# A change to a kernel

A Trainium2 kernel in raw Bass for eight cores. Each change is traced through the code before it is run; then its result is given, and at the end why.

## The inputs

The reference program's inputs, by name, type and shape, before any split over the cores:

~~~text
x: float32 [8, 112, 1024]
ctx_4096: float32 [8, 375, 1024]
L0_attn_W_in: float32 [4096, 1024]
L0_attn_conv_w: float32 [2048, 4]
L0_attn_conv_b: float32 [2048]
L0_attn_W_x: float32 [96, 2048]
L0_attn_W_dt: float32 [2048, 64]
L0_attn_b_dt: float32 [2048]
L0_attn_A_log: float32 [2048, 16]
L0_attn_D: float32 [2048]
L0_attn_W_out: float32 [1024, 2048]
L0_ffn_router_weight: float32 [64, 1024]
L0_ffn_router_bias: float32 [64]
L0_ffn_expert_bias: float32 [64, 1024]
~~~

## The kernel

This version passes the check below. Parts that the changes do not touch are left out, as marked.

~~~python
import concourse.bass as bass
from concourse import mybir
from contextlib import ExitStack
F32 = mybir.dt.float32
ALU = mybir.AluOpType
ACT = mybir.ActivationFunctionType
AX = mybir.AxisListType
NCORES = 8
L, H = 112, 1024
DI, NS, R, KC = 2048, 16, 64, 4
SK, E = 375, 64
P = 128
NI, NK = DI // P, H // P
HALF = H // 2
SSM = R + 2 * NS
SC = SK // 3
LN_EPS, RMS_EPS = 1e-5, 1e-6
LOG_EXP = "natural_log_exp_and_others"
GT = 4
NG = NI // GT
ST = 2
NU = 4
SUBS = NI // ST
UPS = NS // NU
UNITS = SUBS * UPS
# ... lines 26 to 56 stand in the diff
def decoder_layer(nc, x, ctx, ctx_t, w_in, w_out, w_x, w_dt, consts, means, w_router, b_router, e_bias, out):
    bc_rows = nc.dram_tensor("bc_rows", (2, NS * L), F32, kind="Internal").ap()
# ... lines 59 to 66 stand in the diff
        xn = sb("xn", [L, H])
        xnT = sb("xnT", [P, NK, L])
        xs = sb("xs", [P, NI, L])
        xd = sb("xd", [P, NI, L])
        wr = sb("wr", [P, SLOTS, NK * P])
        wx = sb("wx", [P, NI, SSM])
        wdt = sb("wdt", [R + 1, DI])
        cst = sb("cst", [P, NCONST])
        a_neg = sb("a_neg", [P, NI, NS])
        mean_w = sb("mean_w", [SSM, SSM])
        ident = sb("ident", [P, P])
        ssm = sb("ssm", [SSM, L])
        ssm_sq = sb("ssm_sq", [SSM, L])
        ssm_rs = sb("ssm_rs", [SSM, 2, L])
        ts = sb("ts", [R + 1, L])
        bc = sb("bc", [SSM, L])
        bc_all = sb("bc_all", [P, 2, NS, L])
# ... lines 84 to 95 stand in the diff
        rb = sb("rb", [P, E])
        eb = sb("eb", [E, H])
        ones = sb("ones", [P, 1])
        kmean = sb("kmean", [SC, 3])
        kmean_all = sb("kmean_all", [P, SK])
        logit = sb("logit", [L, E])
        eps = sb("eps", [P, 2])
        stats = sb("stats", [L, 3, 28])
        e_s = sb("e_s", [L, SK])
        eT = sb("eT", [SC, 3, L])
        sm = sb("sm", [L, 16])
        e_r = sb("e_r", [L, E])
        rest = sb("rest", [L, E])
        w_r = sb("w_r", [L, E])
        rT = sb("rT", [E, L])
        res = sb("res", [L, H])
        def const(name):
            at, n = CONST[name]
            return cst[:, at:at + n]
# ... lines 115 to 132 stand in the diff
        kT_in, kv_in, rw_in, eb_in = sem("kT_in"), sem("kv_in"), sem("rw_in"), sem("eb_in")
        w_used = sem("w_used")
        setup = sem("setup")
        ones_ready = sem("ones_ready")
        decay_zero = sem("decay_zero")
        stat = sem("stat")
        mv_ready, lv_ready, rs_ready, xn_ready = sem("mv_ready"), sem("lv_ready"), sem("rs_ready"), sem("xn_ready")
        xT_full = sem("xT_full")
# ... lines 141 to 153 stand in the diff
        out_done = sem("out_done")
        x1_ready, s_full, max_ready, e_ready, rec_ready = (sem(n) for n in ("x1_ready", "s_full", "max_ready", "e_ready", "rec_ready"))
        eT_full, eT_ready, pv_full, x2_ready = (sem(n) for n in ("eT_full", "eT_ready", "pv_full", "x2_ready"))
        l_full, rmax_ready, er_ready, top = (sem(n) for n in ("l_full", "rmax_ready", "er_ready", "top"))
        wr_ready, wT_full, wT_ready, wsum_ready = (sem(n) for n in ("wr_ready", "wT_full", "wT_ready", "wsum_ready"))
        kmean_ready, kmean_full, kmean_copied = sem("kmean_ready"), sem("kmean_full"), sem("kmean_copied")
        kT_centred, wsum_full, rw_centred = sem("kT_centred"), sem("wsum_full"), sem("rw_centred")
        last_hc, l_ready, esum_ready = sem("last_hc"), sem("l_ready"), sem("esum_ready")
# ... lines 162 to 169 stand in the diff
            return t[:, k * HALF:(k + 1) * HALF]
        def quarter(t, k):
            return t[:, k * QUARTER:(k + 1) * QUARTER]
        block = stack.enter_context(nc.Block())
        @block.sync
        def _(sp):
            def load_tile(n):
                kind, t = USES[n]
                src = {"x": w_in[t], "gate": w_in[(NI + t) % (2 * NI)], "out": w_out[t % NI]}[kind]
                if n >= SLOTS:
# ... lines 180 to 206 stand in the diff
            sp.dma_start(quarter(out, 3), quarter(res, 3)).then_inc(stored, 16)
            sp.wait_ge(stored, 48)
        @block.gpsimd
        def _(pool):
            pool.memset(ident[:, :], 0.0).then_inc(setup, 1)
            pool.memset(eps[:, 0:1], LN_EPS)
            pool.memset(eps[:, 1:2], RMS_EPS).then_inc(setup, 1)
# ... lines 214 to 220 stand in the diff
                d = dsk[:, tiles].unsqueeze(2).to_broadcast([P, GT, L])
                pool.tensor_tensor(xd[:, tiles, :], xs[:, tiles, :], d, ALU.mult).then_inc(xd_ready, 1)
            pool.wait_ge(const_in, 16)
            for g in range(NG):
                skip(g)
            pool.wait_ge(xd_ready, NG)
            for q in range(UNITS - 1):
                n0 = NU * (q % UPS)
                if q == 0:
                    pool.wait_ge(bc_copied, 2)
                elif q < UPS:
                    pool.wait_ge(bc_in[q - 1], 16)
                pool.wait_ge(scan_done, q + 1)
# ... lines 234 to 243 stand in the diff
                pool.tensor_tensor(kT[:, k, :], kT[:, k, :], kmean_all[:, :], ALU.add).then_inc(kT_centred, 1)
        @block.scalar
        def _(act):
            def norm_scale(k):
                act.wait_ge(mv_ready, k + 1)
                act.activation(stats[:, k, LOGV:LOGV + 1], stats[:, k, VAR:VAR + 1], ACT.Ln, bias=eps[0:L, 0:1]).then_inc(lv_ready, 1)
                act.wait_ge(lv_ready, k + 1)
                act.activation(stats[:, k, RSTD:RSTD + 1], stats[:, k, LOGV:LOGV + 1], ACT.Exp, scale=-0.5).then_inc(rs_ready, 1)
            def norm_columns(k):
                for p, (a, b) in enumerate(PIECES[k]):
# ... lines 254 to 265 left out
            def silu(i):
                act.wait_ge(conv_step, (KC - 1) * (i + 1))
                act.activation(xs[:, i, :], xs[:, i, :], ACT.Silu).then_inc(x_silu, 1)
            for i in range(NI):
                act.wait_ge(w_used, USE[("x", i)] + 1)
                act.activation(xs[:, i, :], XB[i % 4][:, 0:L], ACT.Identity, bias=cb[:, i:i + 1],
                               scale=cw[:, i, KC - 1:KC]).then_inc(conv_started, 1)
                if i:
                    silu(i - 1)
# ... lines 275 to 283 stand in the diff
            def soft_exp(p):
                act.wait_ge(z_abs, p + 1)
                act.activation(soft[:, 1, 0:dt_columns(p)], soft[:, 0, 0:dt_columns(p)], ACT.Exp, scale=-1.0).then_inc(z_exp, 1)
            def soft_log(p):
                act.wait_ge(z_exp, p + 1)
# ... lines 289 to 294 stand in the diff
            def gate_log(g):
                act.wait_ge(g_exp, g + 1)
                act.activation(gate[:, 1, :], gate[:, 0, :], ACT.Ln, bias=1.0).then_inc(g_log, 1)
            def gate_sigmoid(g):
                act.wait_ge(g_log, g + 1)
                if g:
                    act.wait_ge(sg_ready, g)
# ... lines 302 to 320 stand in the diff
            def y_rows(s):
# ... lines 322 to 358 stand in the diff
                if c:
                    act.wait_ge(kmean_ready, c)
# ... lines 361 to 380 stand in the diff
            act.dma_start(quarter(out, 2), quarter(res, 2)).then_inc(stored, 16)
        @block.tensor
        def _(pe):
            def turn(o, i, start=True, stop=True):
                k = i.shape[0]
                return pe.matmul(o, lhsT=i, rhs=ident[0:k, 0:k], start=start, stop=stop, is_transpose=True)
            def rows_turn(k, src, ready, p):
                pe.wait_ge(ready, p + 1)
                a, b = PIECES[k][p]
                for j in range(a, b):
                    last = turn(XNT[k][p][:, (j - a) * L:(j - a + 1) * L], src[:, j * P:(j + 1) * P])
# ... lines 392 to 396 left out
            def project(what, o, ks=range(NK)):
                w = weights(what) if ks[0] == 0 else wr[:, USE[what] % SLOTS, :]
                for k in ks:
                    last = pe.matmul(o, lhsT=w[:, k * P:(k + 1) * P], rhs=xnT[:, k, :], start=(k == 0), stop=(k == NK - 1))
                if ks[-1] == NK - 1:
                    last.then_inc(w_used, 1)
            def x_tile(i, ks=range(NK)):
                if i >= 4 and ks[0] == 0:
                    pe.wait_ge(conv_step, (KC - 1) * (i - 3))
# ... lines 406 to 472 stand in the diff
                if t < NI - ST and k == 1:
                    last.then_inc(w_used, 1)
            def router_sums():
                pe.wait_ge(rw_in, 32)
                for k in range(NK):
                    last = pe.matmul(OUT[1][:, 0:E], lhsT=ones[:, :].to_broadcast([P, P]), rhs=rw[:, k, :],
# ... lines 479 to 495 stand in the diff
                pe.wait_ge(xT_ready, p + 1)
                x_tile(0, range(a, b))
            for i in range(1, NI):
# ... lines 499 to 505 left out
            gate_tile(0, range(0, 5))
            for i in range(NI - 3, NI):
                ssm_tile(i)
            gate_tile(0, range(5, 8))
# ... lines 510 to 541 stand in the diff
            out_tile(NI - 3, [0])
            y_back(SUBS - 1)
            out_tile(NI - 3, [1])
            for t in (NI - 2, NI - 1):
                out_tile(t, [0])
            out_tile(NI - 2, [1])
            rows_turn(1, rows, x1_ready, 0)
            out_tile(NI - 1, [1])
            for p, (a, b) in enumerate(PIECES[1]):
# ... lines 551 to 557 stand in the diff
            router_sums()
            for c in range(3):
                pe.wait_ge(e_ready, min(c, 1) + 1)
                turn(ET[c][0:SC, 0:L], e_s[:, c * SC:(c + 1) * SC]).then_inc(eT_full, 1)
            for p, (at, n) in enumerate(((0, HALF), (HALF, QUARTER), (HALF + QUARTER, QUARTER))):
                for c in range(3):
# ... lines 564 to 566 left out
                    last = pe.matmul(PV[p][0:L, 0:n], lhsT=eT[:, c, :], rhs=kv[:, c, at:at + n],
                                     start=(c == 0), stop=(c == 2))
                last.then_inc(pv_full, 1)
            pe.wait_ge(rw_centred, 1)
            rows_turn(2, rows, x2_ready, 1)
            for p, (a, b) in enumerate(PIECES[2]):
                pe.wait_ge(xT_ready, BEFORE[2] + p + 1)
# ... lines 574 to 584 stand in the diff
                pe.matmul(MIX[p][0:L, 0:QUARTER], lhsT=rT[:, :], rhs=quarter(eb, p),
                          start=True, stop=True).then_inc(mix_full, 1)
        @block.vector
        def _(dve):
            def moments(k, p, columns):
                dve.bn_stats(stats[:, k, 6 * p:6 * p + 6], columns).then_inc(stat, 1)
            def norm_stats(k, pieces, total):
                dve.wait_ge(stat, total)
                dve.bn_aggr(stats[:, k, MEAN:VAR + 1], stats[:, k, 0:6 * pieces]).then_inc(mv_ready, 1)
# ... lines 594 to 600 left out
            for p in range(4):
                dve.tensor_scalar(quarter(xn, p), quarter(rows, p), stats[:, 0, MEAN:MEAN + 1], stats[:, 0, RSTD:RSTD + 1],
                                  ALU.subtract, ALU.mult).then_inc(xn_ready, 1)
            dve.wait_ge(a_exp, 1)
            dve.tensor_scalar(a_neg[:, :, :], a_neg[:, :, :], -1.0, None, ALU.mult).then_inc(a_ready, 1)
            dve.wait_ge(const_in, 16)
            for i in range(NI):
                dve.wait_ge(conv_started, i + 1)
                for back in range(1, KC):
                    if back > 1:
                        dve.wait_ge(conv_step, (KC - 1) * i + back - 1)
# ... lines 612 to 650 stand in the diff
                    dve.wait_ge(bc_in[q - 1], 16)
                if q >= DRIVES:
# ... lines 653 to 659 stand in the diff
                dve.wait_ge(decay_ready, q + 1)
                dve.wait_ge(drive_done, q + 1)
# ... lines 662 to 677 stand in the diff
                if q == UNITS - 1:
                    dve.wait_ge(scan_done, UNITS)
# ... lines 680 to 693 stand in the diff
                dve.tensor_tensor(half(rows, part), half(rows, part), OUT[part][0:L, :], ALU.add).then_inc(x1_ready, 1)
                dve.wait_ge(x1_ready, part + 1)
# ... lines 696 to 702 stand in the diff
            for c in range(3):
                dve.wait_ge(eT_full, c + 1)
                dve.tensor_copy(eT[:, c, :], ET[c][0:SC, 0:L]).then_inc(eT_ready, 1)
            dve.wait_ge(e_ready, 2)
            dve.tensor_tensor(sm[:, 1:2], sm[:, 10:11], sm[:, 11:12], ALU.add).then_inc(esum_ready, 1)
            dve.wait_ge(esum_ready, 1)
            dve.reciprocal(sm[:, 2:3], sm[:, 1:2]).then_inc(rec_ready, 1)
            dve.wait_ge(wsum_full, 1)
            dve.scalar_tensor_tensor(rw[:, :, :], OUT[1][:, 0:E].unsqueeze(1).to_broadcast([P, NK, E]), -1.0 / H, rw[:, :, :],
                                     ALU.mult, ALU.add).then_inc(rw_centred, 1)
            dve.wait_ge(rec_ready, 1)
            for p, (at, n) in enumerate(((0, HALF), (HALF, QUARTER), (HALF + QUARTER, QUARTER))):
                dve.wait_ge(pv_full, p + 1)
                dve.scalar_tensor_tensor(rows[:, at:at + n], PV[p][0:L, 0:n], sm[:, 2:3],
                                         rows[:, at:at + n], ALU.mult, ALU.add).then_inc(x2_ready, 1)
                dve.wait_ge(x2_ready, p + 1)
                for m in range(at // QUARTER, (at + n) // QUARTER):
                    moments(2, m, quarter(rows, m))
# ... lines 721 to 727 stand in the diff
            dve.wait_ge(top, 2)
            dve.tensor_scalar(sm[:, 3:4], sm[:, 8:9], -1.0, None, ALU.mult).then_inc(rmax_ready, 1)
            dve.match_replace(rest[:, :], sm[:, 8:16], logit[:, :], TAKEN).then_inc(top, 1)
            dve.wait_ge(top, 3)
            dve.wait_ge(er_ready, 1)
            dve.scalar_tensor_tensor(w_r[:, :], rest[:, :], TAKEN, e_r[:, :], ALU.is_equal, ALU.mult).then_inc(wr_ready, 1)
            dve.reciprocal(sm[:, 5:6], sm[:, 4:5]).then_inc(top, 1)
            dve.wait_ge(wr_ready, 1)
            dve.reduce_sum(sm[:, 7:8], w_r[:, :], AX.X).then_inc(wsum_ready, 1)
# ... lines 737 to 749 left out
def kernel(**inputs):
# ... lines 751 to 770 left out
    ctx_t = a["ctx_4096"].reshape(NCORES, SK, NK, P).transpose(0, 3, 2, 1)
# ... lines 772 to 775 left out
    args = [nc.dram_tensor(k, in_maps[0][k].shape, F32, kind="ExternalInput").ap() for k in order]
    args.append(nc.dram_tensor("out", (L, H), F32, kind="ExternalOutput").ap())
# ... lines 778 to 780 left out
~~~

## The check

Each version is built for the chip and then run in the instruction-level simulator with its race detector on. The run must end, and the outputs must be finite and agree with the reference within bounds. A version can fail by a data race, a semaphore race, a deadlock, NaN or inf, wrong values, a read of memory that it has not written, or a refusal by the build. The simulator fills memory that was never written with NaN and refuses most reads of bytes that still belong to an earlier tile.

## Change 1, to the kernel above

~~~diff
--- before.py
+++ after.py
@@ -26,31 +26,30 @@
 UPG = UNITS // NG
 W = GT * L
 LAG = 2
-DECAYS, DRIVES, STATES = 3, 3, 4
+DECAYS, DRIVES, STATES = 2, 3, 4
 SLOTS = 11
-GATE_AT = list(range(2 * GT)) + [11, 15, 19, 20]
-OUT_AT = [UPS * s + 8 + i for s in range(SUBS - 2) for i in range(ST)]
-JOBS = {}
-for _t, _u in enumerate(GATE_AT):
-    JOBS.setdefault(_u, []).append(("gate", GT + _t))
-for _t, _u in enumerate(OUT_AT):
-    JOBS.setdefault(_u, []).append(("out", _t))
-JOBS[UNITS] = [("out", t) for t in range(NI - 2 * ST, NI)]
-USES = [("x", t) for t in range(NI)] + [("gate", t) for t in range(GT)] + [j for u in sorted(JOBS) for j in JOBS[u]]
+USES = [("x", t) for t in range(NI)] + [("gate", t) for t in range(NI)] + [("out", t) for t in range(NI)]
 USE = {what: n for n, what in enumerate(USES)}
-AHEAD = NI + 2 * GT
+CONTEXT_AT = 2 * NI
 SSM_FROM = 6
 PIECES = [[(0, 2), (2, 4), (4, 6), (6, 8)], [(0, 4), (4, 8)], [(0, 4), (4, 6), (6, 8)]]
 BEFORE = [sum(len(p) for p in PIECES[:k]) for k in range(len(PIECES))]
 QUARTER = H // 4
 MEAN, VAR, LOGV, RSTD = range(24, 28)
-XD_POOL = [1, 2, 3, 4]
 TAKEN = -3.4028234663852886e38
 WARM = 5
-GATE_ACT = {1: 0, 5: 1, 9: 2, 21: 3}
-GATE_DVE = {3: 0, 7: 1, 11: 2, 23: 3}
-DT_PE, DT_ACT, DT_DVE = 2, 3, 5
-DT_PARTS = [(0, ST), (ST, GT)] + [(GT * g, GT * (g + 1)) for g in range(1, NG)]
+DT_PARTS = [(0, 2), (2, 4), (4, 8), (12, 16), (8, 12)]
+EARLY = 3
+GATE_TILES = {2: [4], 3: [5], 4: [6], 5: [7], 7: [8], 8: [9], 9: [10, 11], 11: [12], 12: [13], 13: [14], 14: [15]}
+DT_PE = {0: 1, 4: 2, 8: 3, 12: 4}
+OUT_TILES = {**{17 + t: t for t in range(NI - 4)}, 31: NI - 4}
+SOFT_ACT = {0: 1, 4: 2, 8: 3, 12: 4}
+LOG_ACT = {0: 1, 5: 2, 9: 3, 13: 4}
+COPY_ACT = {2: 1, 6: 2, 10: 3, 14: 4}
+STEP_DVE = {1: 1, 6: 2, 10: 3, 14: 4}
+DRIVE_DVE = {1: 1, 7: 2, 10: 3, 15: 4}
+GATE_ACT = {2: 0, 6: 1, 10: 2, 15: 3}
+GATE_DVE = {3: 0, 8: 1, 11: 2, 16: 3}
 CONST = {"conv_w": (0, NI * KC), "conv_b": (NI * KC, NI), "a_log": (NI * (KC + 1), NI * NS),
          "d_skip": (NI * (KC + 1 + NS), NI)}
 NCONST = NI * (KC + 2 + NS)
@@ -59,8 +58,8 @@
     with ExitStack() as stack:
         def sb(name, shape):
             return stack.enter_context(nc.sbuf_tensor(name, shape, F32))
-        def bank(name):
-            return stack.enter_context(nc.psum_tensor(name, [P, 512], F32))
+        def bank(name, banks=1):
+            return stack.enter_context(nc.psum_tensor(name, [P, 512 * banks], F32))
         def sem(name):
             return stack.enter_context(nc.semaphore(name))
         rows = sb("rows", [L, H])
@@ -84,12 +83,12 @@
         soft = sb("soft", [P, 3, W])
         gate = sb("gate", [P, 3, W])
         sg = sb("sg", [P, NI, L])
-        u = sb("u", [P, 2, GT, L])
-        decay = sb("decay", [P, DECAYS, NU, ST, L])
+        dt = sb("dt", [P, NI, L])
+        u_last = sb("u_last", [P, W])
         drv = sb("drv", [P, DRIVES, NU, ST, L])
         h = sb("h", [P, STATES, NU, ST, L])
         y_t = sb("y_t", [L, 2, ST * P])
-        v = sb("v", [P, 2, ST, L])
+        v = sb("v", [P, NI, L])
         kT = sb("kT", [P, NK, SK])
         kv = sb("kv", [SC, 3, H])
         rw = sb("rw", [P, NK, E])
@@ -115,18 +114,22 @@
         cw = const("conv_w").rearrange("p (i k) -> p i k", i=NI)
         cb = const("conv_b")
         dsk = const("d_skip")
-        Z = [bank("z0"), bank("z1")]
-        GB = bank("gate_bank")
-        Y = [bank("y0"), bank("y1")]
-        YT = bank("y_turned")
-        OUT = [bank("out0"), bank("out1")]
-        XB = [GB, OUT[1], YT, Y[1]]
-        XNT = [(Z[0], Z[1], OUT[0], Y[0]), (GB, YT), (GB, YT, Y[0])]
-        ET = (Z[0], GB, YT)
-        PV = (Y[0], Y[1], OUT[0])
-        MIX = (OUT[0], OUT[1], GB, YT)
-        DT_BANK = (Z[0], YT, Z[1], Z[0], Z[1])
-        GATE_BANK = [OUT[0], OUT[1], GB, GB]
+        D = [bank("decay0", 2), bank("decay1", 2)]
+        U, YB = bank("u"), bank("y")
+        M = [bank("shared0"), bank("shared1")]
+        DA, DB = [d[:, 0:512] for d in D], [d[:, 512:1024] for d in D]
+        decay = [d[:, 0:NU * ST * L].rearrange("p (n i t) -> p n i t", n=NU, i=ST) for d in D]
+        u = U[:, 0:W].rearrange("p (j t) -> p j t", j=GT)
+        Y, YT = YB[0:L, 0:ST * P], YB[:, ST * P:ST * (P + L)]
+        OUT = M
+        XB = [DA[0], DB[0], DA[1], DB[1]]
+        XNT = [(M[0], M[1], U, YB), (DA[1], DB[1]), (DA[1], DB[1], YB)]
+        KMEAN, SCORE, TURNED = DA[0], DB[0], DA[0]
+        ET = (DA[0], DA[1], DB[1])
+        PV = (YB, U, M[0])
+        MIX = (M[0], M[1], DA[1], DB[1])
+        DT_BANK = (M[0], M[0], M[1], M[0], M[1])
+        GATE_BANK = (M[1], M[0], M[1], M[0])
         x_in = [sem("x_in0"), sem("x_in1")]
         const_in, wx_in, wdt_in, mean_in = sem("const_in"), sem("wx_in"), sem("wdt_in"), sem("mean_in")
         w_in_sem = [sem(f"w_in{s}") for s in range(SLOTS)]
@@ -141,13 +144,13 @@
         xT_ready = sem("xT_ready")
         a_exp, a_ready = sem("a_exp"), sem("a_ready")
         conv_started, conv_step, x_silu = sem("conv_started"), sem("conv_step"), sem("x_silu")
-        xd_ready, xd_added = sem("xd_ready"), sem("xd_added")
+        xd_ready = sem("xd_ready")
         ssm_full, ssm_copied, sq_ready, mean_full = sem("ssm_full"), sem("ssm_copied"), sem("sq_ready"), sem("mean_full")
         ms_log, ms_rs, ts_ready, bc_ready = sem("ms_log"), sem("ms_rs"), sem("ts_ready"), sem("bc_ready")
         bc_full, bc_copied, bc_stored = sem("bc_full"), sem("bc_copied"), sem("bc_stored")
         bc_in = [sem(f"bc_in{c}") for c in range(1, UPS)]
         z_full, z_abs, z_exp, z_log = sem("z_full"), sem("z_abs"), sem("z_exp"), sem("z_log")
-        dt_ready, u_ready = sem("dt_ready"), sem("u_ready")
+        dt_ready, dt_copied, u_ready, u_moved = sem("dt_ready"), sem("dt_copied"), sem("u_ready"), sem("u_moved")
         g_exp, g_log, g_sig, sg_ready = sem("g_exp"), sem("g_log"), sem("g_sig"), sem("sg_ready")
         decay_ready, drive_done, scan_done, hc_done = sem("decay_ready"), sem("drive_done"), sem("scan_done"), sem("hc_done")
         summed, y_out, y_turned, v_ready = sem("summed"), sem("y_out"), sem("y_turned"), sem("v_ready")
@@ -162,8 +165,9 @@
         mix_full, res_ready, stored = (sem(n) for n in ("mix_full", "res_ready", "stored"))
         x3_ready = [sem("x3_ready0"), sem("x3_ready1")]
         def dt_part(tile):
-            part = [first <= tile < end for first, end in DT_PARTS].index(True)
-            return part, (tile - DT_PARTS[part][0]) * L
+            return [first <= tile < end for first, end in DT_PARTS].index(True)
+        def part_tiles(part):
+            return slice(*DT_PARTS[part])
         def dt_columns(part):
             return (DT_PARTS[part][1] - DT_PARTS[part][0]) * L
         def half(t, k):
@@ -180,27 +184,18 @@
                     sp.wait_ge(w_used, n - SLOTS + 1)
                 sp.dma_start(wr[:, n % SLOTS, :], src).then_inc(w_in_sem[n % SLOTS], 16)
             sp.dma_start(half(rows, 0), half(x, 0)).then_inc(x_in[0], 16)
-            def broadcast():
-                sp.wait_ge(bc_ready, 1)
-                sp.dma_start(bc_rows.rearrange("s (n t) -> (s n) t", n=NS), bc[R:SSM, :]).then_inc(bc_stored, 16)
-                sp.wait_ge(bc_stored, 16)
-                for c in range(1, UPS):
-                    part = bc_rows[:, c * NU * L:(c + 1) * NU * L]
-                    sp.dma_start(bc_all[:, :, c * NU:(c + 1) * NU, :].rearrange("p s n t -> p s (n t)"),
-                                 part.partition_broadcast(P)).then_inc(bc_in[c - 1], 16)
             for n in range(len(USES)):
-                if n == AHEAD:
-                    broadcast()
                 load_tile(n)
                 if n == SSM_FROM:
                     sp.dma_start(wx[:, :, :], w_x).then_inc(wx_in, 16)
                 if n == 11:
                     sp.dma_start(wdt[:, :], w_dt).then_inc(wdt_in, 16)
-            sp.dma_start(kv[:, :, :], ctx.rearrange("(c p) n -> p c n", p=SC)).then_inc(kv_in, 16)
-            sp.dma_start(kT[:, :, :], ctx_t).then_inc(kT_in, 16)
-            sp.dma_start(rw[:, :, :], w_router).then_inc(rw_in, 16)
-            sp.dma_start(rb[:, :], b_router[0, :].partition_broadcast(P)).then_inc(rw_in, 16)
-            sp.dma_start(eb[:, :], e_bias).then_inc(eb_in, 16)
+                if n == CONTEXT_AT:
+                    sp.dma_start(kv[:, :, :], ctx.rearrange("(c p) n -> p c n", p=SC)).then_inc(kv_in, 16)
+                    sp.dma_start(kT[:, :, :], ctx_t).then_inc(kT_in, 16)
+                    sp.dma_start(rw[:, :, :], w_router).then_inc(rw_in, 16)
+                    sp.dma_start(rb[:, :], b_router[0, :].partition_broadcast(P)).then_inc(rw_in, 16)
+                    sp.dma_start(eb[:, :], e_bias).then_inc(eb_in, 16)
             sp.wait_ge(res_ready, 2)
             sp.dma_start(half(out, 0), half(res, 0)).then_inc(stored, 16)
             sp.wait_ge(res_ready, 4)
@@ -214,7 +209,6 @@
             pool.wait_ge(setup, 2)
             pool.affine_select(out=ident[:, :], in_=ident[:, :], compare_op=ALU.not_equal, fill=1.0, base=0,
                                pattern=[[-1, P]], channel_multiplier=1).then_inc(setup, 1)
-            pool.memset(decay[:, :, :, :, 0:1].rearrange("p s n i t -> p (s n i) t"), 0.0).then_inc(decay_zero, 1)
             def skip(g):
                 pool.wait_ge(x_silu, GT * (g + 1))
                 tiles = slice(GT * g, GT * (g + 1))
@@ -234,10 +228,6 @@
                 c_n = bc_all[:, 1, n0:n0 + NU, :].unsqueeze(2).to_broadcast([P, NU, ST, L])
                 hc = h[:, q % STATES, :, :, :]
                 pool.tensor_tensor(hc, hc, c_n, ALU.mult).then_inc(hc_done, 1)
-                if q % UPS == 0 and q // UPS in XD_POOL:
-                    pool.wait_ge(hc_done, q + 1)
-                    first = h[:, q % STATES, 0, :, :]
-                    pool.tensor_tensor(first, first, xd[:, ST * (q // UPS):ST * (q // UPS + 1), :], ALU.add).then_inc(xd_added, 1)
             pool.wait_ge(kT_in, 16)
             pool.wait_ge(kmean_copied, 1)
             for k in range(NK):
@@ -275,9 +265,11 @@
             silu(NI - 1)
             act.preload_act_table_set(LOG_EXP)
             act.wait_ge(mean_full, 1)
-            act.activation(ssm_rs[:, 0, :], YT[0:SSM, 0:L], ACT.Ln, bias=eps[0:SSM, 1:2]).then_inc(ms_log, 1)
+            act.activation(ssm_rs[:, 0, :], M[0][0:SSM, 0:L], ACT.Ln, bias=eps[0:SSM, 1:2]).then_inc(ms_log, 1)
             act.wait_ge(ms_log, 1)
             act.activation(ssm_rs[:, 1, :], ssm_rs[:, 0, :], ACT.Exp, scale=-0.5).then_inc(ms_rs, 1)
+            act.wait_ge(bc_ready, 1)
+            act.dma_start(bc_rows.rearrange("s (n t) -> (s n) t", n=NS), bc[R:SSM, :]).then_inc(bc_stored, 16)
             def soft_abs(p):
                 act.wait_ge(z_full, p + 1)
                 act.activation(soft[:, 0, 0:dt_columns(p)], DT_BANK[p][:, 0:dt_columns(p)], ACT.Abs).then_inc(z_abs, 1)
@@ -289,6 +281,10 @@
                 if p:
                     act.wait_ge(dt_ready, p)
                 act.activation(soft[:, 2, 0:dt_columns(p)], soft[:, 1, 0:dt_columns(p)], ACT.Ln, bias=1.0).then_inc(z_log, 1)
+            def dt_copy(p):
+                act.wait_ge(*((u_ready, p + 1) if p in (1, EARLY) else (dt_ready, p + 1)))
+                act.copy(dt[:, part_tiles(p), :].rearrange("p i t -> p (i t)"),
+                         DT_BANK[p][:, 0:dt_columns(p)]).then_inc(dt_copied, 1)
             def gate_exp(g):
                 act.wait_ge(w_used, USE[("gate", GT * g + GT - 1)] + 1)
                 act.activation(gate[:, 0, :], GATE_BANK[g][:, 0:W], ACT.Exp, scale=-1.0).then_inc(g_exp, 1)
@@ -302,19 +298,18 @@
                 act.activation(gate[:, 2, :], gate[:, 1, :], ACT.Exp, scale=-1.0).then_inc(g_sig, 1)
             def bc_copy(s):
                 act.wait_ge(bc_full, s + 1)
-                act.copy(bc_all[:, s, 0:NU, :].rearrange("p n t -> p (n t)"),
-                         (Z[1], OUT[1])[s][:, 0:NU * L]).then_inc(bc_copied, 1)
+                act.copy(bc_all[:, s, 0:NU, :].rearrange("p n t -> p (n t)"), YB[:, 0:NU * L]).then_inc(bc_copied, 1)
             def decays(q, parts):
                 sub, n0 = q // UPS, NU * (q % UPS)
                 for part in parts:
                     n, i = part // ST, part % ST
                     tile = ST * sub + i
-                    p, at = dt_part(tile)
                     if part == 0:
-                        act.wait_ge(u_ready, p + 1)
+                        p = dt_part(tile)
+                        act.wait_ge(*((dt_copied, p) if p else (dt_ready, 1)))
                         if q >= DECAYS:
                             act.wait_ge(scan_done, q - DECAYS + 1)
-                    ins = act.activation(decay[:, q % DECAYS, n, i, 1:L], DT_BANK[p][:, at + 1:at + L], ACT.Exp,
+                    ins = act.activation(decay[q % DECAYS][:, n, i, 1:L], dt[:, tile, 1:L], ACT.Exp,
                                          scale=a_neg[:, tile, n0 + n:n0 + n + 1])
                     if part == NU * ST - 1:
                         ins.then_inc(decay_ready, 1)
@@ -322,37 +317,39 @@
                 act.wait_ge(summed, UPS * (s + 1))
                 if s >= 2:
                     act.wait_ge(y_turned, s - 1)
-                act.copy(y_t[:, s % 2, :], Y[s % 2][0:L, 0:ST * P]).then_inc(y_out, 1)
+                act.copy(y_t[:, s % 2, :], Y).then_inc(y_out, 1)
             soft_abs(0)
             soft_exp(0)
             soft_log(0)
-            for s in range(2):
-                bc_copy(s)
-            act.wait_ge(decay_zero, 1)
+            bc_copy(0)
+            act.wait_ge(decay_zero, 2)
             act.wait_ge(a_ready, 1)
-            decays(0, range(NU * ST))
+            decays(0, range(NU * ST // 2))
+            act.wait_ge(bc_stored, 16)
+            for c in range(1, UPS):
+                part = bc_rows[:, c * NU * L:(c + 1) * NU * L]
+                act.dma_start(bc_all[:, :, c * NU:(c + 1) * NU, :].rearrange("p s n t -> p s (n t)"),
+                              part.partition_broadcast(P)).then_inc(bc_in[c - 1], 16)
+            decays(0, range(NU * ST // 2, NU * ST))
+            bc_copy(1)
             for q in range(UNITS):
                 if q < UNITS - 1:
                     decays(q + 1, range(NU * ST // 2))
+                if q in COPY_ACT:
+                    dt_copy(COPY_ACT[q])
+                if q % UPS == 1 and q >= UPS:
+                    y_rows(q // UPS - 1)
+                if q in SOFT_ACT:
+                    soft_abs(SOFT_ACT[q])
+                    soft_exp(SOFT_ACT[q])
+                if q < UNITS - 1:
+                    decays(q + 1, range(NU * ST // 2, NU * ST))
+                if q in LOG_ACT:
+                    soft_log(LOG_ACT[q])
                 if q in GATE_ACT:
                     gate_exp(GATE_ACT[q])
-                if q - 1 in GATE_ACT:
-                    gate_log(GATE_ACT[q - 1])
-                if q % UPS == 2 and q >= UPS:
-                    y_rows(q // UPS - 1)
-                if q % UPG == DT_ACT and q // UPG < NG - 1:
-                    soft_abs(q // UPG + 2)
-                    soft_exp(q // UPG + 2)
-                if q < UNITS - 1:
-                    decays(q + 1, range(NU * ST // 2, NU * ST))
-                if q == 0:
-                    soft_abs(1)
-                    soft_exp(1)
-                    soft_log(1)
-                if q - 1 in GATE_ACT:
-                    gate_sigmoid(GATE_ACT[q - 1])
-                if q % UPG == DT_ACT + 1 and q // UPG < NG - 1:
-                    soft_log(q // UPG + 2)
+                    gate_log(GATE_ACT[q])
+                    gate_sigmoid(GATE_ACT[q])
             act.wait_ge(kv_in, 16)
             act.wait_ge(dt_ready, len(DT_PARTS))
             for c in range(3):
@@ -361,20 +358,20 @@
                 act.activation(soft[0:SC, :, :].rearrange("p s t -> p (s t)")[:, 0:H], kv[:, c, :], ACT.Identity,
                                scale=-1.0 / H, accum_out=kmean[:, c:c + 1]).then_inc(kmean_ready, 1)
             act.wait_ge(kmean_full, 1)
-            act.copy(kmean_all[:, :], Z[0][:, 0:SK]).then_inc(kmean_copied, 1)
+            act.copy(kmean_all[:, :], KMEAN[:, 0:SK]).then_inc(kmean_copied, 1)
             y_rows(SUBS - 1)
             norm_columns(1)
             norm_scale(1)
             act.wait_ge(max_ready, 1)
             for n, (a, b) in enumerate(((0, SC), (SC, SK))):
-                act.activation(e_s[:, a:b], Z[1][0:L, a:b], ACT.Exp, bias=sm[:, 0:1],
+                act.activation(e_s[:, a:b], SCORE[0:L, a:b], ACT.Exp, bias=sm[:, 0:1],
                                scale=stats[:, 1, RSTD:RSTD + 1], accum_out=sm[:, 10 + n:11 + n]).then_inc(e_ready, 1)
             norm_columns(2)
             norm_scale(2)
             act.wait_ge(rmax_ready, 1)
             act.activation(e_r[:, :], logit[:, :], ACT.Exp, bias=sm[:, 3:4], accum_out=sm[:, 4:5]).then_inc(er_ready, 1)
             act.wait_ge(wT_full, 1)
-            act.copy(rT[:, :], Z[0][0:E, 0:L]).then_inc(wT_ready, 1)
+            act.copy(rT[:, :], TURNED[0:E, 0:L]).then_inc(wT_ready, 1)
             act.wait_ge(wsum_ready, 4)
             act.activation(half(xn, 1), half(rows, 1), ACT.Identity, bias=sm[:, 9:10], scale=sm[:, 8:9]).then_inc(x3_ready[1], 1)
             act.wait_ge(res_ready, 3)
@@ -406,67 +403,69 @@
                 project(("x", i), XB[i % 4][:, 0:L], ks)
             def ssm_tile(i):
                 pe.wait_ge(x_silu, i + 1)
-                last = pe.matmul(Y[0][0:SSM, 0:L], lhsT=wx[:, i, :], rhs=xs[:, i, :], start=(i == 0), stop=(i == NI - 1))
+                last = pe.matmul(YB[0:SSM, 0:L], lhsT=wx[:, i, :], rhs=xs[:, i, :], start=(i == 0), stop=(i == NI - 1))
                 if i == NI - 1:
                     last.then_inc(ssm_full, 1)
             def gate_tile(t, ks=range(NK)):
                 g, j = t // GT, t % GT
-                if g == 1 and j == 0 and ks[0] == 0:
-                    pe.wait_ge(bc_copied, 2)
-                if g == 3 and j == 0 and ks[0] == 0:
-                    pe.wait_ge(sg_ready, 3)
+                if j == 0 and ks[0] == 0:
+                    if g == 1:
+                        pe.wait_ge(u_ready, 2)
+                        pe.wait_ge(dt_copied, 1)
+                    if g == 2:
+                        pe.wait_ge(u_ready, 3)
+                        pe.wait_ge(dt_copied, 2)
+                    if g == 3:
+                        pe.wait_ge(u_ready, EARLY + 1)
+                        pe.wait_ge(dt_copied, EARLY)
                 project(("gate", t), GATE_BANK[g][:, j * L:(j + 1) * L], ks)
             def dt_tiles(p):
-                if p >= 3:
-                    pe.wait_ge(decay_ready, UPG * (p - 2))
-                    pe.wait_ge(u_ready, p - 1)
-                for t in range(*DT_PARTS[p]):
-                    at = dt_part(t)[1]
-                    last = pe.matmul(DT_BANK[p][:, at:at + L], lhsT=wdt[:, t * P:(t + 1) * P], rhs=ts[:, :],
+                if p == 1:
+                    pe.wait_ge(dt_ready, 1)
+                if p >= 2:
+                    pe.wait_ge(sg_ready, p - 1)
+                for j, t in enumerate(range(*DT_PARTS[p])):
+                    last = pe.matmul(DT_BANK[p][:, j * L:(j + 1) * L], lhsT=wdt[:, t * P:(t + 1) * P], rhs=ts[:, :],
                                      start=True, stop=True)
                 last.then_inc(z_full, 1)
             def broadcast(s):
+                if s:
+                    pe.wait_ge(bc_copied, s)
                 for n in range(NU):
                     pick = ident[R:SSM, R + s * NS + n:R + s * NS + n + 1].to_broadcast([2 * NS, P])
-                    last = pe.matmul((Z[1], OUT[1])[s][:, n * L:(n + 1) * L], lhsT=pick, rhs=bc[R:SSM, :],
+                    last = pe.matmul(YB[:, n * L:(n + 1) * L], lhsT=pick, rhs=bc[R:SSM, :],
                                      start=True, stop=True)
                 last.then_inc(bc_full, 1)
             def sum_states(q):
                 sub = q // UPS
-                o = Y[sub % 2]
+                if q == 0:
+                    pe.wait_ge(bc_copied, 2)
                 if q % UPS == 0:
-                    if sub >= 2:
-                        pe.wait_ge(y_out, sub - 1)
-                    if sub in XD_POOL:
-                        pe.wait_ge(xd_added, XD_POOL.index(sub) + 1)
-                    else:
-                        pe.wait_ge(xd_ready, sub // 2 + 1)
-                        for i in range(ST):
-                            turn(o[0:L, i * P:(i + 1) * P], xd[:, ST * sub + i, :], start=(i == 0), stop=False)
+                    if sub:
+                        pe.wait_ge(v_ready, sub)
+                    pe.wait_ge(xd_ready, sub // 2 + 1)
+                    for i in range(ST):
+                        turn(Y[:, i * P:(i + 1) * P], xd[:, ST * sub + i, :], start=(i == 0), stop=False)
                 pe.wait_ge(*((hc_done, q + 1) if q < UNITS - 1 else (last_hc, 1)))
                 for n in range(NU):
                     for i in range(ST):
                         end = q % UPS == UPS - 1 and n == NU - 1 and i == ST - 1
-                        begin = q % UPS == 0 and n == 0 and i == 0 and sub in XD_POOL
-                        last = turn(o[0:L, i * P:(i + 1) * P], h[:, q % STATES, n, i, :], start=begin, stop=end)
+                        last = turn(Y[:, i * P:(i + 1) * P], h[:, q % STATES, n, i, :], start=False, stop=end)
                 last.then_inc(summed, 1)
             def y_back(s):
                 pe.wait_ge(y_out, s + 1)
-                if s == 0:
-                    pe.wait_ge(decay_ready, UPG)
-                if s:
-                    pe.wait_ge(v_ready, s)
                 for i in range(ST):
                     last = turn(YT[:, i * L:(i + 1) * L], y_t[:, s % 2, i * P:(i + 1) * P])
                 last.then_inc(y_turned, 1)
             def out_tile(t, parts=range(2)):
-                s, i = t // ST, t % ST
                 if t == 0:
-                    pe.wait_ge(sg_ready, 2)
+                    pe.wait_ge(sg_ready, NG)
+                    pe.wait_ge(u_ready, len(DT_PARTS))
+                    pe.wait_ge(dt_copied, len(DT_PARTS) - 1)
                 w = weights(("out", t))
-                pe.wait_ge(v_ready, s + 1)
+                pe.wait_ge(v_ready, t // ST + 1)
                 for k in parts:
-                    last = pe.matmul(OUT[k][0:L, :], lhsT=v[:, s % 2, i, :], rhs=w[:, k * HALF:(k + 1) * HALF],
+                    last = pe.matmul(OUT[k][0:L, :], lhsT=v[:, t, :], rhs=w[:, k * HALF:(k + 1) * HALF],
                                      start=(t == 0), stop=(t == NI - 1))
                     if t == NI - 1:
                         last.then_inc(out_done, 1)
@@ -479,17 +478,16 @@
                                      start=(k == 0), stop=(k == NK - 1))
                 last.then_inc(wsum_full, 1)
             def context_means():
-                pe.wait_ge(u_ready, NG)
-                pe.wait_ge(decay_ready, UPG * (NG - 1))
+                pe.wait_ge(scan_done, UNITS - 1)
                 pe.wait_ge(kmean_ready, 3)
                 for c in range(3):
-                    last = turn(Z[0][:, c * SC:(c + 1) * SC], kmean[:, c:c + 1].to_broadcast([SC, P]))
+                    last = turn(KMEAN[:, c * SC:(c + 1) * SC], kmean[:, c:c + 1].to_broadcast([SC, P]))
                 last.then_inc(kmean_full, 1)
             def keep_warm(count, o):
                 for _ in range(count):
                     pe.matmul(o[:, 0:P], lhsT=ident[:, :], rhs=ident[:, :], start=True, stop=True)
             pe.wait_ge(setup, 3)
-            keep_warm(10, Y[0])
+            keep_warm(10, YB)
             for p in range(len(PIECES[0])):
                 rows_turn(0, xn, xn_ready, p)
             for p, (a, b) in enumerate(PIECES[0]):
@@ -510,32 +508,34 @@
             gate_tile(1, range(0, 2))
             pe.wait_ge(mean_in, 16)
             pe.wait_ge(sq_ready, 1)
-            pe.matmul(YT[0:SSM, 0:L], lhsT=mean_w[:, :], rhs=ssm_sq[:, :], start=True, stop=True).then_inc(mean_full, 1)
+            pe.matmul(M[0][0:SSM, 0:L], lhsT=mean_w[:, :], rhs=ssm_sq[:, :], start=True, stop=True).then_inc(mean_full, 1)
             gate_tile(1, range(2, 7))
             pe.wait_ge(wdt_in, 16)
             pe.wait_ge(ones_ready, 2)
             pe.wait_ge(ts_ready, 1)
-            for p in range(2):
-                dt_tiles(p)
+            dt_tiles(0)
             pe.wait_ge(bc_ready, 1)
-            for s in range(2):
-                broadcast(s)
+            broadcast(0)
             gate_tile(1, range(7, 8))
-            gate_tile(2)
-            gate_tile(3)
-            for q in range(UNITS + 1):
-                if q % UPS == 3 and q // UPS >= 1:
+            gate_tile(2, range(0, 6))
+            broadcast(1)
+            gate_tile(2, range(6, 8))
+            for q in range(UNITS):
+                if q in DT_PE:
+                    dt_tiles(DT_PE[q])
+                if q == 0:
+                    gate_tile(3)
+                first = q >= UPS and q % UPS == 2
+                if q >= LAG and not first:
+                    sum_states(q - LAG)
+                for t in GATE_TILES.get(q, []):
+                    gate_tile(t)
+                if q in OUT_TILES:
+                    out_tile(OUT_TILES[q])
+                if q % UPS == 1 and q >= UPS:
                     y_back(q // UPS - 1)
-                if q % UPG == DT_PE and q // UPG < NG - 1:
-                    if q // UPG == 0:
-                        pe.wait_ge(bc_copied, 2)
-                    dt_tiles(q // UPG + 2)
-                if q >= LAG and q < UNITS:
+                if first:
                     sum_states(q - LAG)
-                for kind, t in JOBS.get(q, []):
-                    if q < UNITS:
-                        (gate_tile if kind == "gate" else out_tile)(t)
-            out_tile(NI - 4)
             sum_states(UNITS - 2)
             context_means()
             sum_states(UNITS - 1)
@@ -551,7 +551,7 @@
                 pe.wait_ge(xT_ready, BEFORE[1] + p + 1)
                 for k in range(a, b):
                     pe.wait_ge(kT_centred, k + 1)
-                    last = pe.matmul(Z[1][0:L, 0:SK], lhsT=xnT[:, k, :], rhs=kT[:, k, :], start=(k == 0), stop=(k == NK - 1))
+                    last = pe.matmul(SCORE[0:L, 0:SK], lhsT=xnT[:, k, :], rhs=kT[:, k, :], start=(k == 0), stop=(k == NK - 1))
                     if k == 1:
                         rows_turn(1, rows, x1_ready, 1)
             last.then_inc(s_full, 1)
@@ -574,11 +574,11 @@
                 for k in range(a, b):
                     if k == 2:
                         rows_turn(2, rows, x2_ready, 2)
-                    last = pe.matmul(Z[1][0:L, 0:E], lhsT=xnT[:, k, :], rhs=rw[:, k, :], start=(k == 0), stop=(k == NK - 1))
+                    last = pe.matmul(SCORE[0:L, 0:E], lhsT=xnT[:, k, :], rhs=rw[:, k, :], start=(k == 0), stop=(k == NK - 1))
             last.then_inc(l_full, 1)
-            keep_warm(WARM, Y[0])
+            keep_warm(WARM, YB)
             pe.wait_ge(wr_ready, 1)
-            turn(Z[0][0:E, 0:L], w_r[:, :]).then_inc(wT_full, 1)
+            turn(TURNED[0:E, 0:L], w_r[:, :]).then_inc(wT_full, 1)
             pe.wait_ge(wT_ready, 1)
             pe.wait_ge(eb_in, 16)
             for p in range(4):
@@ -612,39 +612,48 @@
                     dve.scalar_tensor_tensor(xs[:, i, back:L], XB[i % 4][:, 0:L - back],
                                              cw[:, i, KC - 1 - back:KC - back], xs[:, i, back:L],
                                              ALU.mult, ALU.add).then_inc(conv_step, 1)
+            dve.wait_ge(conv_step, (KC - 1) * NI)
+            for s in range(DECAYS):
+                dve.memset(decay[s][:, :, :, 0:1].rearrange("p n i t -> p (n i) t"), 0.0).then_inc(decay_zero, 1)
             dve.wait_ge(ssm_full, 1)
-            dve.tensor_copy(ssm[:, :], Y[0][0:SSM, 0:L]).then_inc(ssm_copied, 1)
+            dve.tensor_copy(ssm[:, :], YB[0:SSM, 0:L]).then_inc(ssm_copied, 1)
             dve.wait_ge(ssm_copied, 1)
             dve.tensor_tensor(ssm_sq[:, :], ssm[:, :], ssm[:, :], ALU.mult).then_inc(sq_ready, 1)
             dve.wait_ge(ms_rs, 1)
             dve.tensor_tensor(ts[0:R, :], ssm[0:R, :], ssm_rs[0:R, 1, :], ALU.mult).then_inc(ts_ready, 1)
             dve.tensor_tensor(bc[R:SSM, :], ssm[R:SSM, :], ssm_rs[R:SSM, 1, :], ALU.mult).then_inc(bc_ready, 1)
             def step_sizes(p):
+                z = DT_BANK[p][:, 0:dt_columns(p)]
+                o = z if p else dt[:, part_tiles(p), :].rearrange("p i t -> p (i t)")
+                dve.wait_ge(z_log, p + 1)
+                dve.scalar_tensor_tensor(o, z, 0.0, soft[:, 2, 0:dt_columns(p)], ALU.max, ALU.add).then_inc(dt_ready, 1)
+            def drive_inputs(p):
                 first, end = DT_PARTS[p]
-                g, j = first // GT, first % GT
-                z = DT_BANK[p][:, 0:dt_columns(p)]
-                dve.wait_ge(z_log, p + 1)
-                dve.scalar_tensor_tensor(z, z, 0.0, soft[:, 2, 0:dt_columns(p)], ALU.max, ALU.add).then_inc(dt_ready, 1)
-                dve.wait_ge(dt_ready, p + 1)
-                if g >= 2:
-                    dve.wait_ge(drive_done, UPG * (g - 1))
-                dve.tensor_tensor(u[:, g % 2, j:j + end - first, :].rearrange("p i t -> p (i t)"), z,
-                                  xs[:, first:end, :].rearrange("p i t -> p (i t)"), ALU.mult).then_inc(u_ready, 1)
+                j = first % GT
+                z = DT_BANK[p][:, 0:dt_columns(p)] if p else dt[:, part_tiles(p), :].rearrange("p i t -> p (i t)")
+                o = u_last[:, :] if p == EARLY else U[:, j * L:(j + end - first) * L]
+                dve.wait_ge(*((dt_ready, p + 1) if p in (0, 1, EARLY) else (dt_copied, p)))
+                if p != EARLY and first // GT:
+                    dve.wait_ge(drive_done, UPG * (first // GT))
+                dve.tensor_tensor(o, z, xs[:, first:end, :].rearrange("p i t -> p (i t)"), ALU.mult).then_inc(u_ready, 1)
+            def move_early():
+                dve.wait_ge(u_ready, EARLY + 1)
+                dve.wait_ge(drive_done, UPG * (NG - 1))
+                dve.tensor_copy(U[:, 0:W], u_last[:, :]).then_inc(u_moved, 1)
             def silu_gate(g):
                 dve.wait_ge(g_sig, g + 1)
                 dve.tensor_tensor(sg[:, GT * g:GT * (g + 1), :].rearrange("p i t -> p (i t)"), GATE_BANK[g][:, 0:W],
                                   gate[:, 2, :], ALU.mult).then_inc(sg_ready, 1)
             def gated(s):
                 dve.wait_ge(y_turned, s + 1)
-                if s >= 2:
-                    dve.wait_ge(w_used, USE[("out", ST * (s - 2) + ST - 1)] + 1)
                 dve.wait_ge(sg_ready, s // 2 + 1)
-                dve.tensor_tensor(v[:, s % 2, :, :].rearrange("p i t -> p (i t)"), YT[:, 0:ST * L],
+                dve.tensor_tensor(v[:, ST * s:ST * (s + 1), :].rearrange("p i t -> p (i t)"), YT,
                                   sg[:, ST * s:ST * (s + 1), :].rearrange("p i t -> p (i t)"),
                                   ALU.mult).then_inc(v_ready, 1)
             def drive(q):
-                g, sub, n0 = q // UPG, q // UPS, NU * (q % UPS)
-                dve.wait_ge(u_ready, dt_part(ST * sub)[0] + 1)
+                sub, n0 = q // UPS, NU * (q % UPS)
+                p = dt_part(ST * sub)
+                dve.wait_ge(*((u_moved, 1) if p == EARLY else (u_ready, p + 1)))
                 if q == 0:
                     dve.wait_ge(bc_copied, 1)
                 elif q < UPS:
@@ -653,7 +662,7 @@
                     dve.wait_ge(scan_done, q - DRIVES + 1)
                 i0 = ST * (sub % 2)
                 dve.tensor_tensor(drv[:, q % DRIVES, :, :, :],
-                                  u[:, g % 2, i0:i0 + ST, :].unsqueeze(1).to_broadcast([P, NU, ST, L]),
+                                  u[:, i0:i0 + ST, :].unsqueeze(1).to_broadcast([P, NU, ST, L]),
                                   bc_all[:, 0, n0:n0 + NU, :].unsqueeze(2).to_broadcast([P, NU, ST, L]),
                                   ALU.mult).then_inc(drive_done, 1)
             def scan(q):
@@ -662,16 +671,27 @@
                 if q >= STATES:
                     dve.wait_ge(summed, q - STATES + 1)
                 dve.tensor_tensor_scan(h[:, q % STATES, :, :, :].rearrange("p n i t -> p (n i t)"),
-                                       decay[:, q % DECAYS, :, :, :].rearrange("p n i t -> p (n i t)"),
+                                       D[q % DECAYS][:, 0:NU * ST * L],
                                        drv[:, q % DRIVES, :, :, :].rearrange("p n i t -> p (n i t)"),
                                        0.0, ALU.mult, ALU.add).then_inc(scan_done, 1)
             step_sizes(0)
+            drive_inputs(0)
             drive(0)
             for q in range(UNITS):
+                if q in DRIVE_DVE and DRIVE_DVE[q] not in (1, EARLY):
+                    drive_inputs(DRIVE_DVE[q])
+                if q == UPG * (NG - 1) - 1:
+                    move_early()
                 if 0 < q < UNITS - 1:
                     drive(q + 1)
-                if q == UNITS - 1:
-                    gated(SUBS - 2)
+                if q in STEP_DVE:
+                    step_sizes(STEP_DVE[q])
+                if q in DRIVE_DVE and DRIVE_DVE[q] in (1, EARLY):
+                    drive_inputs(DRIVE_DVE[q])
+                if q in GATE_DVE:
+                    silu_gate(GATE_DVE[q])
+                if q % UPS == 2 and q >= UPS:
+                    gated(q // UPS - 1)
                 scan(q)
                 if q == 0:
                     drive(1)
@@ -680,14 +700,6 @@
                     hc = h[:, q % STATES, :, :, :]
                     dve.tensor_tensor(hc, hc, bc_all[:, 1, NS - NU:NS, :].unsqueeze(2).to_broadcast([P, NU, ST, L]),
                                       ALU.mult).then_inc(last_hc, 1)
-                if q == 1:
-                    step_sizes(1)
-                if q in GATE_DVE:
-                    silu_gate(GATE_DVE[q])
-                if q % UPG == DT_DVE and q // UPG < NG - 1:
-                    step_sizes(q // UPG + 2)
-                if q % UPS == 3 and 1 <= q // UPS < SUBS - 1:
-                    gated(q // UPS - 1)
             gated(SUBS - 1)
             for part in range(2):
                 dve.wait_ge(out_done, part + 1)
@@ -696,7 +708,7 @@
                 moments(1, part, half(rows, part))
             norm_stats(1, 2, 4)
             dve.wait_ge(s_full, 1)
-            dve.reduce_max(sm[:, 7:8], Z[1][0:L, 0:SK], AX.X, negate=True).then_inc(top, 1)
+            dve.reduce_max(sm[:, 7:8], SCORE[0:L, 0:SK], AX.X, negate=True).then_inc(top, 1)
             dve.wait_ge(top, 1)
             dve.wait_ge(rs_ready, 2)
             dve.tensor_tensor(sm[:, 0:1], sm[:, 7:8], stats[:, 1, RSTD:RSTD + 1], ALU.mult).then_inc(max_ready, 1)
@@ -721,7 +733,7 @@
             norm_stats(2, 4, 8)
             dve.wait_ge(l_full, 1)
             dve.wait_ge(rs_ready, 3)
-            dve.scalar_tensor_tensor(logit[:, :], Z[1][0:L, 0:E], stats[:, 2, RSTD:RSTD + 1], rb[0:L, :],
+            dve.scalar_tensor_tensor(logit[:, :], SCORE[0:L, 0:E], stats[:, 2, RSTD:RSTD + 1], rb[0:L, :],
                                      ALU.mult, ALU.add).then_inc(l_ready, 1)
             dve.wait_ge(l_ready, 1)
             dve.max(sm[:, 8:16], logit[:, :]).then_inc(top, 1)
~~~

### Trace

1. Hunks in order.
 - Constants: `DECAYS` 3 to 2, new `USES` order, `CONTEXT_AT`, new `DT_PARTS` with tiles 12..15 as part 3 and 8..11 as part 4, and new per-unit tables.
 - Buffers: `u`, `decay` and the small `v` leave SBUF; `dt`, `u_last` and a full `v` enter.
 - PSUM: `D` (two tensors of 2 banks), `U`, `YB`, `M` (two).
 - SP: the bc broadcast moves to ACT; context loads come at n == 32.
 - Pool: no `decay` memset, no xd add.
 - ACT: `dt_copy`, `decays` into PSUM, new unit loop.
 - PE: gate, dt, sum, y and out waits; `KMEAN`, `SCORE`, `TURNED`.
 - DVE: memsets of `D`, `step_sizes`, `drive_inputs`, `move_early`, `gated`, loop order.

2. Space. Removed words per partition: 2·4·112 = 896, 3·4·2·112 = 2688, 2·2·112 = 448, in all 4032. Added: 1792 + 448 + 1792 = 4032. SBUF is unchanged. PSUM is 4 + 2 + 2 = 8 banks, exactly what the Trainium skill's PSUM page gives.

3. Operand legality. The scan takes `D[q % DECAYS][:, 0:896]` (PSUM) and `drv` (SBUF); `drive` takes `u` (PSUM) and `bc_all`; `drive_inputs` takes z and `xs`; `gated` takes YT and `sg`. Each has one PSUM tensor, within the VectorE limit of one. All are fp32. Pool touches no PSUM. One decay slice, columns 449..559, crosses column 512. The one-bank limit is stated for a matmul; the skill allows multi-bank reads. This stays a small risk. No matmul output crosses a bank.

4. Are the zero columns of decay safe? `XB` lies in the four D banks. DVE waits `conv_step` 48, so every PE write and ACT and DVE read of XB is done, then memsets both D tensors, `decay_zero` 2. ACT waits 2 and writes only `1:L`. Nothing else writes D until `context_means`, so column 0 stays 0.

5. Two decay buffers. `decays(q)` waits `scan_done` q-1, so scan(q-2) has left D[q%2]. q=2 waits 1, q=16 waits 15, q=31 waits 30. Scan(q-1) meanwhile reads the other pair of banks. The wait stands at part 0 and covers the second half.

6. M0 and M1, by time.
 - M0: the mean is read by ACT before `ms_rs`, hence before `ts_ready` and `dt_tiles(0)`. `dt_tiles(1)` at PE 0 waits `dt_ready` 1. DVE 1 runs `step_sizes(1)`, `drive_inputs(1)`; ACT 2 copies after `u_ready` 2; gate 4 waits `u_ready` 2 and `dt_copied` 1.
 - Silu_gate(1) at DVE 8 gives `sg_ready` 2, which `dt_tiles(3)` awaits. At DVE 10 come step and `drive_inputs(3)`, then `dt_copy(3)` after `u_ready` 4; gate 12 waits 4 and 3.
 - M1: gates 0..3 end at `sg_ready` 1 before `dt_tiles(2)`. `dt_copy(2)` waits `dt_ready` 3 and `drive_inputs(2)` waits `dt_copied` 2, so ACT and DVE never read M1 together. Gate 8 waits 3 and 2; `dt_tiles(4)` waits `sg_ready` 3.
 - `out_tile(0)` waits `sg_ready` 4, `u_ready` 5, `dt_copied` 4. Both banks are then idle, and no other `start` falls in them during the output sum.

7. Does the swapped part order break a count? Parts run 0,1,2,3,4 in `z_full`, `z_log`, `dt_ready` and `u_ready`, and 1,2,3,4 in `dt_copied`. Sub 4 (tiles 8, 9) is part 4: `decays(16)` at ACT 15 waits `dt_copied` 4, given at ACT 14. Sub 6 is part 3: waits 3, and its drive waits `u_moved`. The numbers agree.

8. One U. `drive_inputs(2)` at DVE 7 waits `drive_done` 8; drives 0..7 are issued by DVE 6. `drive_inputs(4)` at 15 waits 16, with drive(15) at 14. `move_early` at 23 waits 24, with drive(23) at 22, and `u_ready` 4. Part 1 goes to columns 224..447, part 0 to 0..223. The early part goes to `u_last`, so U is not overwritten at 10.

9. Y and YT share bank YB, so collisions and cleared bits must be tested. Sum_states(3) at PE 5, `y_rows(0)` after `summed` 4, `y_back(0)` after `y_out` 1, gated(0) after `y_turned` 1, sum_states(4) at PE 6 after `v_ready` 1. PE leaves YB alone while ACT or DVE reads. The turned rows' `start` clears the bank only after the Y sum was copied. The next xd turn with i=0 clears it again; i=1 finds clear bits and overwrites. The last trip, sub 7: sum_states(28) at PE 30 waits `v_ready` 7 from gated(6) at DVE 30, before scan(30). The shared bank is properly fenced.
 Before the loop: `broadcast(1)` waits `bc_copied` 1, and sum_states(0) waits 2.

10. Deadlock. Scan(q) waits `summed` q-3. Gated(0) precedes scan(6), needing sum_states(3), thus scan(3) and its Pool product; scan(7) needs `summed` 4, reached at PE 5. At ACT 5, `decays(6)` waits `scan_done` 5 before `y_rows(0)`: met by scan(4). PE 8 waits silu_gate(1), which precedes scan(8) and needs only ACT 6. ACT 14 waits `step_sizes(4)` at DVE 14, fed by `soft_log` at ACT 13 and placed before gated(2). Out tiles 0..11 at PE 17..28 need `v_ready` t//2+1; tile 10 at 27 needs gated(5) at DVE 26, tile 12 at 31 needs gated(6). No wait returns to its own waiter.
 Weight order: x 0..15, gates 0..3, then 4..15 at units 2..14, then outputs 0..15, matching `USES`, so slots are released in turn.

11. Broadcast on ACT. `bc_stored` is waited at 16 before the reads of `bc_rows`, and `bc_in` still has one DMA each. ACT's wait for `bc_ready` depends on its own earlier `ms_rs`. Completion is by the full semaphore, as the DMA page requires.

12. Scratch buffers. `gate_sigmoid(g)` waits `sg_ready` g; `soft_log(p)` waits `dt_ready` p; the kmean use of `soft` waits `dt_ready` 5. `y_t` slots wait `y_turned` s-1. `v` is no longer reused, so dropping the `w_used` wait is sound.

13. Tail. `context_means` writes DA[0] after `scan_done` 31, so scan(30) has left D[0]; scan(31) uses D[1]. SCORE is in DB[0], ET in DA0, DA1, DB1, with the XNT[1] copies waited. PV uses YB, U, M0, all drained by `x1_ready`. MIX uses M0, M1 after `x2_ready` and `rw_centred`, and DA1, DB1 after `xT_ready`. TURNED reuses DA0 after the eT copy; the `eT_ready` wait is in a left-out line.

14. Weighing. No certain or possible fault was found in printed lines. The riskiest new access is the sharing of YB by Y and YT; `pe.wait_ge(v_ready, sub)` together with `y_back`'s `y_out` wait closes it. Remaining doubt lies in the bank-crossing ACT write and in unseen lines. The forecast is a pass.

Verdict before the run: it passes the check (chance of passing: 85 in 100).

### Result

The version passed the check. It also gave the right result on a Trainium2 chip.

## Why change 1 passed

A near version failed with a data race:

~~~text
PsumBankConflict: PSUM bank conflict (core 0): DVE READ(shared1) and the earlier Activation READ(shared1) both use PSUM bank 7, partitions 0-31, and nothing orders them: the earlier instruction is Activation instruction #125 and engine DVE is only synchronized with Activation instructions through #120.
Prior Instruction I-452 : ACT TensorCopy wait:S[dt_ready]>=3 out=[dt.float32@dt_set+448:[[1792, 128], [1, 448]]] in=[dt.float32@shared1_set:[[512, 128], [1, 448]]]  update:S[dt_copied]++1
[cut]
~~~

From that version to this one:

~~~diff
--- before.py
+++ after.py
@@ -43,5 +43,5 @@
 GATE_TILES = {2: [4], 3: [5], 4: [6], 5: [7], 7: [8], 8: [9], 9: [10, 11], 11: [12], 12: [13], 13: [14], 14: [15]}
 DT_PE = {0: 1, 4: 2, 8: 3, 12: 4}
-OUT_TILES = {17 + t: t for t in range(NI - 2)}
+OUT_TILES = {**{17 + t: t for t in range(NI - 4)}, 31: NI - 4}
 SOFT_ACT = {0: 1, 4: 2, 8: 3, 12: 4}
 LOG_ACT = {0: 1, 5: 2, 9: 3, 13: 4}
@@ -283,5 +283,5 @@
                 act.activation(soft[:, 2, 0:dt_columns(p)], soft[:, 1, 0:dt_columns(p)], ACT.Ln, bias=1.0).then_inc(z_log, 1)
             def dt_copy(p):
-                act.wait_ge(dt_ready, p + 1)
+                act.wait_ge(*((u_ready, p + 1) if p in (1, EARLY) else (dt_ready, p + 1)))
                 act.copy(dt[:, part_tiles(p), :].rearrange("p i t -> p (i t)"),
                          DT_BANK[p][:, 0:dt_columns(p)]).then_inc(dt_copied, 1)
@@ -540,5 +540,7 @@
             context_means()
             sum_states(UNITS - 1)
+            out_tile(NI - 3, [0])
             y_back(SUBS - 1)
+            out_tile(NI - 3, [1])
             for t in (NI - 2, NI - 1):
                 out_tile(t, [0])
@@ -631,5 +633,5 @@
                 z = DT_BANK[p][:, 0:dt_columns(p)] if p else dt[:, part_tiles(p), :].rearrange("p i t -> p (i t)")
                 o = u_last[:, :] if p == EARLY else U[:, j * L:(j + end - first) * L]
-                dve.wait_ge(dt_ready, p + 1)
+                dve.wait_ge(*((dt_ready, p + 1) if p in (0, 1, EARLY) else (dt_copied, p)))
                 if p != EARLY and first // GT:
                     dve.wait_ge(drive_done, UPG * (first // GT))
~~~

The easiest place to break is the pair of readers of one step-size bank. For part 2, `DT_BANK` gives M[1], and both ACT's `dt_copy(2)` and DVE's `drive_inputs(2)` read its 448 columns.

In the near version ACT waited only for `dt_ready` 3, and DVE for that and for its own `drive_done` 8, so nothing ordered the two reads. Its message shows the ACT side: `wait:S[dt_ready]>=3`, input `shared1`, output `dt_set+448`, which is tile 4, the start of part 2. The DVE instruction is cut, but the printed lines leave only `drive_inputs(2)`: `step_sizes(2)` comes before the copy through `dt_ready` 3, and `silu_gate(2)` waits for `g_sig` 3, which ACT gives after the copy.

This version makes each pair sequential. For parts 2 and 4, DVE waits `(dt_copied, p)`: part 2 waits for 2, which the second copy gives. For parts 1 and 3 the order is reversed: ACT waits `(u_ready, p + 1)`, while DVE waits only `dt_ready`. Neither direction closes a cycle: copy 2 at ACT 6 needs `step_sizes(2)` at DVE 6, ahead of `drive_inputs(2)` at DVE 7, and copy 4 at ACT 14 needs `step_sizes(4)` at DVE 14, ahead of `drive_inputs(4)` at DVE 15. In the reversed pairs, copies 1 and 3 at ACT 2 and 10 wait for `drive_inputs(1)` at DVE 1 and `drive_inputs(3)` at DVE 10, and neither of those waits for a later ACT instruction.

The other lines of the diff, `OUT_TILES` and the two `out_tile(NI - 3, ...)` calls, have no part in this message. By the code they remove a second fault: the near version put `out_tile(12)` at PE 29 ahead of `y_back(6)`, while its wait for `v_ready` 7 needs `gated(6)` and so `y_back(6)`, which would deadlock. No run shown here reports that.

The deciding rule is in the message and in the PSUM page of the Trainium skill: two engines may not access one bank and quadrant at once, reads against reads included. The near version on a chip: not run.

The trace in hindsight. The forecast was right. Step 6 decided it: "`dt_copy(2)` waits `dt_ready` 3 and `drive_inputs(2)` waits `dt_copied` 2, so ACT and DVE never read M1 together", and it gave `u_ready` 2 and 4 for the reversed pairs. Step 14 ranked YB as the riskiest access instead. Step 3 left open the ACT write of columns 449..559 across column 512; the right result on the chip settles it for this kernel. Step 13 rested on a left-out line for the `eT_ready` wait before TURNED reuses DA0.

To carry over. When a change makes a PSUM bank the source of both a ScalarE copy and a VectorE operand, check that one reader waits for the other's completion; a shared wait on the bank's writer does not order two readers.
